# A change to a kernel

A Trainium2 kernel in raw Bass. Each change is traced through the code before it is run; then its result is given, and at the end why.

## The inputs

From the reference program:

~~~python
kernel_name = 'mk_hybrid_d1_jaxref_r8_8e816c'
~~~

The reference program's inputs, by name, type and shape:

~~~text
L0_attn_a_x: float32 [16, 256, 128]
L0_attn_a_Wq: float32 [128, 128]
L0_attn_a_bq: float32 [128]
L0_attn_a_Wk: float32 [128, 128]
L0_attn_a_bk: float32 [128]
L0_attn_a_Wv: float32 [128, 128]
L0_attn_a_bv: float32 [128]
L0_attn_a_Wo: float32 [128, 128]
L0_attn_a_bo: float32 [128]
L0_attn_a_W1: float32 [128, 512]
L0_attn_a_b1: float32 [512]
L0_attn_a_W2: float32 [512, 128]
L0_attn_a_b2: float32 [128]
L0_attn_a_g1: float32 [128]
L0_attn_a_beta1: float32 [128]
L0_attn_a_g2: float32 [128]
L0_attn_a_beta2: float32 [128]
L0_attn_b_Wq: float32 [128, 1024]
L0_attn_b_bq: float32 [1024]
L0_attn_b_Wk: float32 [128, 1024]
L0_attn_b_bk: float32 [1024]
L0_attn_b_Wv: float32 [128, 1024]
L0_attn_b_bv: float32 [1024]
L0_attn_b_Wo: float32 [1024, 128]
L0_attn_b_bo: float32 [128]
L0_ffn_Wqkv: float32 [384, 128]
L0_ffn_bqkv: float32 [384]
L0_ffn_Wo: float32 [128, 128]
L0_ffn_bo: float32 [128]
L0_ffn_g1: float32 [128]
L0_ffn_be1: float32 [128]
L0_ffn_g2: float32 [128]
L0_ffn_be2: float32 [128]
L0_ffn_Wg: float32 [8, 128]
L0_ffn_W1: float32 [8, 128, 512]
L0_ffn_b1: float32 [8, 512]
L0_ffn_W2: float32 [8, 512, 128]
L0_ffn_b2: float32 [8, 128]
~~~

## The kernel

This version passes the check below. Parts that the changes do not touch are left out, as marked.

~~~python
from contextlib import ExitStack, contextmanager
import numpy as np
import concourse.bass as bass
from concourse import mybir
F32 = mybir.dt.float32
I32 = mybir.dt.int32
U32 = mybir.dt.uint32
ALU = mybir.AluOpType
ACT = mybir.ActivationFunctionType
AX = mybir.AxisListType
P = 128
D = 128
S, B = 16, 256
T = S * B
NT = T // P
PAIRS = NT // 2
HA = 16
HM, DM = 4, 32
HB, DB = 16, 64
F = 512
FC = F // P
# ... lines 22 to 27 stand in the diff
FAR = -1e30
def pipeline(eng, n, depth, unroll, body, first):
    assert first >= depth - 1 and (n - first) % unroll == 0
    def peeled(i):
        body(i, i, lambda k: 0 <= i - k < n, lambda k: (i - k) // unroll)
    for i in range(first):
        peeled(i)
    if n > first:
        with eng.Fori(0, (n - first) // unroll) as j:
            for u in range(first, first + unroll):
                body(j * unroll + u, u, lambda k: True, lambda k: j + (u - k) // unroll)
    for i in range(n, n + depth - 1):
        peeled(i)
def after(eng, sem, count):
    if not (isinstance(count, int) and count <= 0):
        eng.wait_ge(sem, count)
def build(nc, A, out):
    ctx = ExitStack()
    with ctx:
        def sb(name, shape, dt=F32):
            return ctx.enter_context(nc.sbuf_tensor(name, shape, dt))
        def sem(name):
            return ctx.enter_context(nc.semaphore(name))
        bank = [ctx.enter_context(nc.psum_tensor(f"bank{b}", [P, 512], F32)) for b in range(4)]
        wide = ctx.enter_context(nc.psum_tensor("wide", [P, 2048], F32))
        bank += [wide[:, 512 * b:512 * (b + 1)] for b in range(4)]
# ... lines 54 to 61 stand in the diff
        half_neg = sb("half_neg", [P, 8])
# ... lines 63 to 67 left out
        lower = sb("lower", [P, P])
        ones = sb("ones", [P, P])
        rank_w = sb("rank_w", [P, E])
# ... lines 71 to 77 stand in the diff
        wa1 = sb("wa1", [P, F])
# ... lines 79 to 83 left out
        g2f, b2f = sb("g2f", [P, D]), sb("b2f", [P, D])
# ... lines 85 to 91 left out
        ident4 = ident[:, :].unsqueeze(1).to_broadcast([P, 4, P])
        wb_o = sb("wb_o", [P, HB // 2, D])
# ... lines 94 to 100 stand in the diff
        spread_m = sb("spread_m", [P, 3, 2, 6])
        rstd = sb("rstd", [P, 3, 6])
        z0 = sb("z0", [P, 3, 2, D])
        z1 = sb("z1", [P, 3, 2, D])
        zt = sb("zt", [P, 3, 2, 2 * P])
        q_t = sb("q_t", [P, 3, 2 * P])
        v_r = sb("v_r", [P, 3, 2, P + 2])
        att_t = sb("att_t", [P, 3, 2 * P])
        tmp = sb("tmp", [P, 3, 2, D])
        xout = sb("xout", [P, 3, 2, D])
        sc = sb("sc", [P, 3, 2, HM, 32])
# ... lines 112 to 135 stand in the diff
            for shape in shapes:
# ... lines 137 to 145 left out
            return cut
        wb_t, wa_raw, wa1_raw, wf_raw, wf_t, wfo_raw, row_a2, centre, fold_a, fold_f = parts(
# ... lines 148 to 161 stand in the diff
        consts_made = sem("consts_made")
        const_step = sem("const_step")
        stats_init = sem("stats_init")
        programs = {"sync": [], "gpsimd": [], "scalar": [], "vector": [], "tensor": []}
        def on(engine):
            def add(f):
                programs[engine].append(f)
                return f
            return add
        @on("gpsimd")
        def _(pool):
            nc.gpsimd.memset(zero[:, :], 0.0).then_inc(const_step, 1)
            nc.gpsimd.memset(ones[:, :], 1.0).then_inc(const_step, 1)
            nc.gpsimd.memset(spread[:, :], ROW).then_inc(const_step, 1)
            nc.gpsimd.memset(half_neg[:, :], -0.5).then_inc(const_step, 1)
            nc.gpsimd.memset(hats[:, :, :], HAT)
# ... lines 178 to 184 stand in the diff
                                               pattern=pattern, channel_multiplier=mult)
            select(ident[:, :], zero[:, :], [[-1, P]], 0, 1, ALU.not_equal, 1.0).then_inc(const_step, 1)
            select(lower[:, :], ones[:, :], [[1, P]], 0, -1, ALU.is_gt, 0.0).then_inc(const_step, 1)
# ... lines 188 to 193 left out
            nc.gpsimd.iota(steps[:, :], [[P, NT]], base=0, channel_multiplier=0,
                           allow_small_or_imprecise_dtypes=True).then_inc(const_step, 1)
            nc.gpsimd.iota(tile_no[:, :], [[1, ET]], base=0, channel_multiplier=0,
# ... lines 197 to 211 stand in the diff
            return v.rearrange("(n a) -> n a", a=1)
        X_PARTS = ((0, 2), (2, 8), (8, 16), (16, 24), (24, 32))
        x_in = [sem(f"x_in{n}") for n in range(len(X_PARTS))]
# ... lines 215 to 238 left out
        def _(sp):
            xs = a["x"].rearrange("s (h p) d -> p (s h) d", p=P)
            for n, (lo, hi) in enumerate(X_PARTS):
                sp.dma_start(xa[:, lo:hi, :], xs[:, lo:hi, :]).then_inc(x_in[n], 16)
                if n == 0:
                    for dst, src in loads_a:
# ... lines 245 to 261 stand in the diff
            dve.wait_ge(w_a_in, 16 * len(loads_a))
            dve.wait_ge(consts_made, 1)
# ... lines 264 to 267 left out
            nc.vector.tensor_scalar(fold_f[:, :], centre[:, :], col[:, 2:3], col16[:, 3:4], ALU.mult,
                                    ALU.add).then_inc(folds_made, 1)
            nc.vector.tensor_reduce(out=far[:, :], in_=blk16.rearrange("p (q c) -> p c q", q=4), axis=AX.X,
                                    op=ALU.add).then_inc(fold_step, 1)
# ... lines 272 to 277 stand in the diff
                        dst=dst, **kw)
# ... lines 279 to 283 left out
        turned = [dict(width=3 * D, turns=[(n * D, wf_raw[:, n, :], ident[:, :]) for n in range(3)], dst=wf_t[:, :]),
                  dict(width=D, turns=[(0, wfo_raw[:, :], ident[:, :])], dst=wf_o[:, :]),
                  dict(width=E, turns=[(0, wg_raw[:, :], ident[0:E, 0:E])], dst=wg_t[:, :])]
# ... lines 287 to 327 left out
        def _(pe):
            pe.wait_ge(consts_made, 1)
            pe.wait_ge(w_a_in, 16 * len(loads_a))
            pe.wait_ge(rows_made, 1)
            pe.wait_ge(folds_made, 1)
            hat_products(pe, hats_a, 0)
        @on("scalar")
        def _(act):
            hat_copies(act, hats_a, 0)
        def tile(x, n):
            return x[:, bass.ds(n, 1), :].rearrange("p a d -> p (a d)")
        def both(x, n):
            return x[:, bass.ds(n * 2, 2), :]
# ... lines 341 to 373 left out
        TT, QM, KV, ND, WO, W2B = bank[0], bank[1], bank[2], bank[3], bank[6], bank[7]
# ... lines 375 to 532 left out
                    nc.vector.tensor_tensor(att_t[:, c, :], ND[:, 0:256], den[:, c, :], ALU.mult).then_inc(g["att_t"], 1)
# ... lines 534 to 540 left out
        def _(pool):
            g = a_s
            pool.wait_ge(w_a_in, 16 * len(loads_a))
            def body(i, s, has, lap):
                c = s % 2
                made = [(g["stats2"], i - 5)] * has(6) + [(g["stats0"], i + 1)] * has(0) + [(g["stats1"], i - 2)] * has(3)
                roots(pool, c, i, 6, made, g["step"], g["rstd"])
                if has(6):
                    after(pool, g["x1"], i - 7)
                    nc.gpsimd.tensor_tensor(xres[:, c, :, :], both(xa, i - 6), b2a[:, :].unsqueeze(1).to_broadcast([P, 2, D]),
                                            ALU.add).then_inc(g["xres"], 1)
            pipeline(pool, PAIRS, A_DEPTH, 2, body, A_FIRST)
        @on("sync")
        def _(sp):
            g = a_s
            rows = x1_dram[:, :].rearrange("(h p s) d -> p h s d", p=P, s=S)
            def body(i, s, has, lap):
                if has(6):
                    sp.wait_ge(g["x1"], i - 5)
                    sp.dma_start(rows[:, :, bass.ds(i - 6, 1), :].rearrange("p h a d -> p h (a d)"),
                                 xout[:, s % 2, :, :]).then_inc(a_stored[s % 2], 16)
            pipeline(sp, PAIRS, A_DEPTH, 2, body, A_FIRST)
        @on("tensor")
        def _(pe):
            pe.wait_ge(w_o_in, 16 * len(loads_o))
            hat_products(pe, hats_f + hats_b, N_A)
        @on("scalar")
        def _(act):
            hat_copies(act, hats_f, N_A)
            act.wait_ge(a_s["x1"], PAIRS)
            hat_copies(act, hats_b, N_A + len(hats_f))
        @on("vector")
        def _(dve):
            dve.wait_ge(hat_kept, N_HATS)
            nc.vector.memset(k_x[:, :, :, :, :, :], 0.0).then_inc(off_blocks, 1)
            nc.vector.memset(p_t[:, :, :, :, :], 0.0).then_inc(off_blocks, 1)
# ... lines 577 to 590 stand in the diff
                    sp.wait_ge(sem_, count)
                rows = src_dram[:, :].rearrange("(t p) d -> p t d", p=P)
                for k in range(G_PARTS):
                    part = slice(k * NT // G_PARTS, (k + 1) * NT // G_PARTS)
                    sp.dma_start(xa[:, part, :], rows[:, part, :]).then_inc(x_back[k], 16)
            @on("tensor")
            def _(pe):
                g = m_s
                pe.wait_ge(off_blocks, 2)
                def body(i, s, has, lap):
# ... lines 601 to 641 left out
                        last.then_inc(g["v_rows"], 1)
# ... lines 643 to 649 stand in the diff
                        last.then_inc(g["gate"], 1)
                    if has(3):
                        pe.wait_ge(g["p_t"], o + i - 2)
                        pe.wait_ge(g["v"], o + i - 2)
                        after(pe, g["att_t"], o + i - 3)
                        for t in range(2):
                            for h in range(HM):
                                last = nc.tensor.matmul(AV[DM * h:DM * (h + 1), t * P:(t + 1) * P],
# ... lines 658 to 664 stand in the diff
                def body(i, s, has, lap):
                    c1, c2, c3 = ((s - k) % 3 for k in (1, 2, 3))
# ... lines 667 to 672 left out
                    if has(1):
# ... lines 674 to 681 left out
                        nc.scalar.activation(v_r[:, c1, :, 0:P], VB[:, 0:256].rearrange("p (t n) -> p t n", t=2),
                                             ACT.Copy).then_inc(g["v"], 1)
# ... lines 684 to 702 stand in the diff
                                lo = k * PAIRS // G_PARTS
                                if i == lo or (i == FIRST - 1 and lo > i):
# ... lines 705 to 712 left out
                        nc.vector.tensor_reduce(out=sums[:, c3, :], in_=p, axis=AX.X, op=ALU.add).then_inc(g["sum"], 1)
# ... lines 714 to 729 left out
                    if has(3):
                        dve.wait_ge(g["prob"], o + i - 2)
                        for q in range(4):
                            rows = slice(32 * q, 32 * q + 32)
                            last = nc.vector.transpose(
                                p_t[rows, c3, :, :, 32 * q:32 * q + 32].rearrange("p t h k -> p (t h) k"),
                                sc[rows, c3, :, :, :].rearrange("p t h k -> p (t h) k"))
                        last.then_inc(g["p_t"], 1)
# ... lines 738 to 743 stand in the diff
                                                           ALU.subtract, ALU.mult)
                        last.then_inc(g["z1"], 1)
                    if has(0):
# ... lines 747 to 773 stand in the diff
                def link(instruction):
# ... lines 775 to 873 stand in the diff
                        for m in range(FC):
# ... lines 875 to 884 left out
                    if has(2):
# ... lines 886 to 889 left out
                        for m in range(FC):
                            nc.tensor.matmul(VB[c2][:, 0:P], hid_e[:, c2, m, :], we_t[:, c2, F + m * P:F + (m + 1) * P],
# ... lines 892 to 898 stand in the diff
                def body(i, s, has, lap):
                    c, c1 = s % 3, (s - 1) % 3
# ... lines 901 to 903 left out
                    if has(1):
                        act.wait_ge(g["hid_a"], o + i)
                        nc.scalar.activation(hid_e[:, c1, 0:2, :], HA_[:, 0:256].rearrange("p (m t) -> p m t", m=2),
                                             ACT.Relu).then_inc(g["relu_a"], 1)
                    if has(0):
                        after(act, g["hid_b"], o + i - 2)
# ... lines 910 to 917 stand in the diff
                def body(i, s, has, lap):
                    c, c1 = s % 3, (s - 1) % 3
# ... lines 920 to 929 left out
                    if has(4):
                        dve.wait_ge(g["rstd"], o + i - 3)
                        nc.vector.scalar_tensor_tensor(out=tmp[:, c1, 0, :], in0=VB[c1][:, 0:P], scalar=mv[:, c1, 0:1],
                                                       in1=g2f[:, :], op0=ALU.subtract, op1=ALU.mult).then_inc(g["tmp"], 1)
                    if has(3):
                        dve.wait_ge(g["agg"], o + i - 2)
# ... lines 936 to 971 stand in the diff
                "out", "x3")}
            x_b = [sem(f"b_x_in{k}") for k in range(4)]
            b_stored = [sem(f"b_stored{k}") for k in range(3)]
            DEPTH, FIRST = 5, 7
            TB, MB, OB = bank[0], bank[1], bank[2]
# ... lines 977 to 988 stand in the diff
                        sp.wait_ge(b_s["x3"], i - 3)
                        sp.dma_start(x3_rows[:, :, bass.ds(i - 4, 1), :].rearrange("p h a d -> p h (a d)"),
                                     xout[:, (s - 4) % 3, :, :]).then_inc(b_stored[(s - 4) % 3], 16)
                pipeline(sp, PAIRS, DEPTH, 3, body, FIRST)
            @on("gpsimd")
            def _(pool):
                g = b_s
                def body(i, s, has, lap):
                    roots(pool, s % 3, i, 2, [(g["stats0"], i + 1)], g["step"], g["rstd"])
                    pool.wait_ge(g["z0"], i + 1)
                    nc.gpsimd.tensor_tensor(z1[:, s % 3, :, :], z0[:, s % 3, :, :], hats[:, :, :], ALU.add).then_inc(g["z"], 1)
                pipeline(pool, PAIRS, 1, 3, body, FIRST)
# ... lines 1001 to 1061 left out
            def _(dve):
                g = b_s
                def body(i, s, has, lap):
                    c, c1, c2 = ((s - k) % 3 for k in (0, 1, 2))
                    if has(0):
# ... lines 1067 to 1073 stand in the diff
                        after(dve, b_stored[c1], lap(4) * 16)
                        nc.vector.tensor_tensor(xout[:, c1, :, :], OB[:, 0:256].rearrange("p (t d) -> p t d", t=2),
# ... lines 1076 to 1081 left out
                    if has(2):
                        dve.wait_ge(g["u"], i * 2 - 2)
                        nc.vector.tensor_copy(u_sb[:, c2, 1024:2048], wide[:, 1024:2048]).then_inc(g["u_b"], 1)
                pipeline(dve, PAIRS, DEPTH, 3, body, FIRST)
# ... lines 1086 to 1103 stand in the diff
            for stage in programs["sync"]:
                stage(eng)
        @block.gpsimd
        def _(eng):
            for stage in programs["gpsimd"]:
                stage(eng)
        @block.scalar
        def _(eng):
            for stage in programs["scalar"]:
                stage(eng)
        @block.vector
        def _(eng):
            for stage in programs["vector"]:
                stage(eng)
        @block.tensor
        def _(eng):
            for stage in programs["tensor"]:
                stage(eng)
# ... lines 1122 to 1133 left out
~~~

## The check

Each version is built for the chip and then run in the instruction-level simulator with its race detector on. The run must end, and the outputs must be finite and agree with the reference within bounds. A version can fail by a data race, a semaphore race, a deadlock, NaN or inf, wrong values, a read of memory that it has not written, or a refusal by the build. The simulator fills memory that was never written with NaN and refuses most reads of bytes that still belong to an earlier tile. The race detector takes semaphore waits and drains, with what follows from them, as order. Queue order serves between TensorE's matmuls and transposes, except in the row-tile case below; on another engine it does not order a compute instruction's write after an earlier compute instruction's read, whatever the distance. It also counts as data races, when nothing orders them, two engines on one PSUM bank and 32-partition quadrant, reads included; two matmuls from different row tiles of one tiling mode into one bank and quadrant; and two Pool instructions in which different Q7 cores both read or both write the same 16 partitions, the cores being counted from each operand's start partition. A wait on an engine's compute instruction covers its earlier compute instructions. Most reads of SBUF or PSUM bytes last written under another tensor's name are refused, padding included.

## Change 1, to the kernel above

~~~diff
--- before.py
+++ after.py
@@ -22,6 +22,8 @@
 E = 8
 ET = (T + E * (P - 1)) // P
 EW = F + F + D
+ROOM = T + P
+PAY = 2 * D + 1
 HAT = 0.125
 ROW = 1.0 / (D * HAT)
 EPS = 1e-5
@@ -54,8 +56,7 @@
         x1_dram = nc.dram_tensor("x1_dram", [T, D], F32)
         x2_dram = nc.dram_tensor("x2_dram", [T, D], F32)
         x3_dram = nc.dram_tensor("x3_dram", [T, D], F32)
-        sorted_dram = [nc.dram_tensor(f"sorted{n}_dram", [ET * P, D], F32) for n in range(2)]
-        moved_dram = [nc.dram_tensor(f"moved{n}_dram", [ET * P, D], F32) for n in range(2)]
+        sorted_dram = [nc.dram_tensor(f"sorted{n}_dram", [E * ROOM, PAY], F32) for n in range(2)]
         ident = sb("ident", [P, P])
         zero = sb("zero", [P, P])
         spread = sb("spread", [1, P])
@@ -71,7 +72,12 @@
         upto = sb("upto", [P, E, E])
         steps = sb("steps", [P, NT])
         tile_no = sb("tile_no", [P, ET])
-        resets = sb("resets", [P, E * NT])
+        rooms = sb("rooms", [P, E])
+        rooms_row = sb("rooms_row", [P, E])
+        reached = sb("reached", [P, 7])
+        b_low = sb("b_low", [P, 1])
+        token_f = sb("token_f", [P, NT])
+        token = sb("token", [P, NT], U32)
         wa_qkv = sb("wa_qkv", [P, 3 * D])
         wa_o = sb("wa_o", [P, D])
         ra0 = sb("ra0", [P, D])
@@ -94,7 +100,6 @@
         qk_t = sb("qk_t", [P, HB, D])
         vo = sb("vo", [P, HB, D])
         xa = sb("xa", [P, NT, D])
-        z1_all = sb("z1_all", [P, NT, D])
         stats = sb("stats", [P, 3, 6, 6])
         both_m = sb("both_m", [P, 3, 2, 6])
         mean = sb("mean", [P, 3, 2, 6])
@@ -112,24 +117,32 @@
         mx = sb("mx", [P, 3, 2 * HM])
         sums = sb("sums", [P, 3, 2 * HM])
         inv = sb("inv", [P, 3, 2 * HM])
-        logit = sb("logit", [P, NT, E])
-        cnt = sb("cnt", [P, E])
-        tot = sb("tot", [P, 2 * E])
+        best = sb("best", [P, 2])
+        seen = sb("seen", [P, 2, E])
+        hot = sb("hot", [P, 3, 2, E])
+        gone = sb("gone", [P, 3, 2, E])
+        place = sb("place", [P, 2, E])
+        pos = sb("pos", [P, 3, 2], U32)
+        room_end = sb("room_end", [P, E])
+        pad_at = sb("pad_at", [P, E], I32)
         n_tiles = sb("n_tiles", [P, E])
         ends = sb("ends", [P, E])
-        base = sb("base", [P, E])
-        pos_f = sb("pos_f", [P, NT])
-        pos = sb("pos", [P, NT], U32)
+        skip = sb("skip", [P, E])
+        last_tile = sb("last_tile", [P, 1])
+        tile_of = sb("tile_of", [P, ET])
         owner_f = sb("owner_f", [P, ET])
         owner = sb("owner", [P, ET], I32)
+        first_f = sb("first_f", [P, ET])
+        first_row = sb("first_row", [P, ET], I32)
+        dest = sb("dest", [P, 3, 1], U32)
         var_e = sb("var_e", [P, 3, 1])
         mv = sb("mv", [P, 3, 2])
-        zs = sb("zs", [P, 3, D])
         gram = sb("gram", [P, 3, P])
         m_sb = sb("m_sb", [P, 3, D])
         early = sb("early", [P, 6144])
         late = sb("late", [P, 6144])
         rows_f = sb("rows_f", [P, 2048])
+        rows_e = sb("rows_e", [P, E * F])
         hid_f = sb("hid_f", [P, 2048])
         def parts(whole, *shapes):
             at, cut = 0, []
@@ -148,14 +161,14 @@
             early, (3, HB // 2, D), (3 * D,), (F,), (3, D), (3 * D,), (D,), (D + F + D,), (P,), (P,), (P,))
         wb_raw, row_b = parts(late, (3, HB * DB), (3 * HB * DB,))
         row_b2, row_f, row_bo, row_a = (r[0:1] for r in parts(rows_f, (E * D,), (4 * D,), (D,), (3 * D,)))
-        row_b1 = z1_all[0:1, :, :].rearrange("p t d -> p (t d)")
+        row_b1 = rows_e[0:1, :]
         row_b, row_a2 = row_b[0:1], row_a2[0:1]
         k_r, exp_q, exp_k, kv, den, xres = parts(
             early[:, 0:3072], (2, 2, P), (2, 2 * P), (2, 2, P), (2, 2, P), (2, 2 * P), (2, 2, D))
         hid, = parts(hid_f, (2, FC, 2 * P))
         k_x, p_t = parts(early, (3, 2, 4, HM, 32), (3, 2, HM, P))
-        we_t, hot, hot_inc, over, place, seen, owner_m, best, ends_m = parts(
-            late, (3, EW), (E, NT), (E, NT), (E, NT), (E, NT), (NT, E), (ET, E), (NT,), (E, E))
+        we_t, over, owner_m, skip_m, ends_m = parts(late, (3, EW), (E, NT), (ET, E), (ET, E), (E, E))
+        pay, zs = parts(rows_e, (3, 2, PAY), (6, PAY))
         hid_e, = parts(hid_f, (3, FC, P))
         u_sb, = parts(late, (3, HB * D))
         blk16 = att_t[:, 0, 0:P]
@@ -178,7 +191,8 @@
             nc.gpsimd.memset(minus1[:, :], -1.0)
             nc.gpsimd.memset(half[:, :, :], 0.5)
             nc.gpsimd.memset(stats[:, :, :, :], 1.0).then_inc(stats_init, 1)
-            nc.gpsimd.memset(resets[:, :], 1.0).then_inc(const_step, 1)
+            nc.gpsimd.iota(rooms[:, :], [[ROOM, E]], base=0, channel_multiplier=0,
+                           allow_small_or_imprecise_dtypes=True).then_inc(const_step, 1)
             pool.wait_ge(const_step, 5)
             def select(out_, in_, pattern, base, mult, op, fill):
                 return nc.gpsimd.affine_select(out=out_, in_=in_, compare_op=op, fill=fill, base=base,
@@ -197,15 +211,17 @@
                            allow_small_or_imprecise_dtypes=True).then_inc(const_step, 1)
             select(upto[:, :, :], ones[:, 0:E * E].rearrange("p (e f) -> p e f", e=E), [[1, E], [-1, E]], 0, 0,
                    ALU.is_ge, 0.0).then_inc(const_step, 1)
-            nc.gpsimd.memset(resets[:, :].rearrange("p (e t) -> p e t", e=E)[:, :, 0], 0.0).then_inc(const_step, 1)
+            select(rooms_row[:, :], rooms[:, :], [[0, E]], 0, -1, ALU.is_ge, 0.0).then_inc(const_step, 1)
             select(blk16, ones[:, :], [[-16, 8], [0, 16]], 0, 1, ALU.is_ge, 0.0).then_inc(const_step, 1)
             pool.wait_ge(const_step, 16)
             select(blk16, blk16, [[16, 8], [0, 16]], 15, -1, ALU.is_ge, 0.0).then_inc(const_step, 1)
-            pool.wait_ge(const_step, 17)
+            select(reached[:, :], ones[:, 0:7], [[-16, 7]], -16, 1, ALU.is_ge, 0.0).then_inc(const_step, 1)
+            nc.gpsimd.iota(token_f[:, :], [[P // 16, NT]], base=0, channel_multiplier=B,
+                           allow_small_or_imprecise_dtypes=True).then_inc(const_step, 1)
+            pool.wait_ge(const_step, 19)
             nc.gpsimd.memset(z0[0:1, 0, 0, 0:1], 0.0).then_inc(consts_made, 1)
         w_a_in = sem("w_a_in")
         w_o_in = sem("w_o_in")
-        zeros_out = sem("zeros_out")
         def row(v):
             return v.rearrange("(a n) -> a n", a=1)
         def column(v):
@@ -245,17 +261,13 @@
                         sp.dma_start(dst, src).then_inc(w_a_in, 16)
             for dst, src in loads_o:
                 sp.dma_start(dst, src).then_inc(w_o_in, 16)
-            sp.wait_ge(consts_made, 1)
-            for d in sorted_dram:
-                for t in range(ET):
-                    sp.dma_start(d[t * P:(t + 1) * P, :], zero[:, :]).then_inc(zeros_out, 16)
-        ZEROS = 16 * 2 * ET
         rows_made = sem("rows_made")
         fold_step = sem("fold_step")
         folds_made = sem("folds_made")
         hat_done = sem("hat_done")
         hat_kept = sem("hat_kept")
         ones_col = sem("ones_col")
+        tokens_made = sem("tokens_made")
         off_blocks = sem("off_blocks")
         @on("vector")
         def _(dve):
@@ -272,6 +284,11 @@
             dve.wait_ge(fold_step, 2)
             nc.vector.tensor_scalar(far[:, :], far[:, :], -1.0, -FAR, ALU.add, ALU.mult).then_inc(fold_step, 1)
             nc.vector.memset(v_r[:, :, :, P:P + 1], 1.0).then_inc(ones_col, 1)
+            nc.vector.tensor_reduce(out=b_low[:, :], in_=reached[:, :], axis=AX.X, op=ALU.add).then_inc(fold_step, 1)
+            dve.wait_ge(fold_step, 4)
+            nc.vector.tensor_scalar_mul(b_low[:, :], b_low[:, :], 1.0 - 16 * B).then_inc(fold_step, 1)
+            dve.wait_ge(fold_step, 5)
+            nc.vector.tensor_scalar(token[:, :], token_f[:, :], b_low[:, 0:1], None, ALU.add).then_inc(tokens_made, 1)
         HAT_BANK = (4, 5)
         def hat(width, lhsT, rhs, bias, dst, **kw):
             return dict(width=width, parts=[(0, width, [(lhsT, rhs)] + ([(spread[:, :], bias)] if bias is not None else []))],
@@ -577,14 +594,19 @@
         G_PARTS = 4
         m_s = {k: sem("m_" + k) for k in (
             "stats0", "stats1", "step", "rstd", "z0", "z1", "turned", "zt", "qk", "kx", "v_rows", "v", "s",
-            "masked", "max", "centred", "exp", "sum", "inv", "prob", "p_t", "att", "att_t", "wo", "gate", "logit",
-            "kept")}
+            "masked", "max", "centred", "exp", "sum", "inv", "prob", "p_t", "att", "att_t", "wo", "gate", "gate_read",
+            "best", "seen", "ranked", "first", "gone0", "hot", "rank", "placed", "pos", "pay_z", "pay_x", "pay_t")}
+        sorted_ = [sem(f"m_sorted{k}") for k in range(3)]
         x_back = [sem(f"m_x{k}") for k in range(G_PARTS)]
+        totals, cleared = sem("m_totals"), sem("m_cleared")
+        LAST = (PAIRS - 1) % 3
         M_BODIES = PAIRS + 4
         def attention_block(n, src_dram, stored_before):
             o, ob = n * PAIRS, n * M_BODIES
-            DEPTH, FIRST = 6, 7
-            TT, QK, VB, SB, WO, AV, GB = (bank[k] for k in range(7))
+            DEPTH, FIRST = 8, 7
+            TT, QK, VB, SB, WO, AV, GB, RB = (bank[k] for k in range(8))
+            def laps(k):
+                return 32 * n * len(range(k, PAIRS, 3))
             @on("sync")
             def _(sp):
                 for sem_, count in stored_before:
@@ -643,7 +665,7 @@
                     if has(5):
                         if not has(1):
                             pe.wait_ge(g["zt"], ob + i)
-                        after(pe, g["logit"], o + i - 5)
+                        after(pe, g["gate_read"], o + i - 5)
                         for t in range(2):
                             last = nc.tensor.matmul(GB[:, t * E:(t + 1) * E], zt[:, c1, 1, t * P:(t + 1) * P], wg[:, :],
                                                     start=True, stop=True)
@@ -658,7 +680,19 @@
                                                         v_r[:, c3, t, DM * h:DM * (h + 1)], p_t[:, c3, t, h, :],
                                                         start=True, stop=True)
                         last.then_inc(g["att"], 1)
-                pipeline(pe, PAIRS, DEPTH, 3, body, FIRST)
+                    if has(6):
+                        c = s % 3
+                        pe.wait_ge(g["hot"], o + i - 5)
+                        after(pe, g["placed"], o + i - 6)
+                        for t in range(2):
+                            cut = slice(t * E, (t + 1) * E)
+                            nc.tensor.matmul(RB[:, cut], lower[:, :], hot[:, c, t, :], start=True, stop=False)
+                            last = nc.tensor.matmul(RB[:, cut], ones[:, :], gone[:, c, t, :], start=False, stop=True)
+                        last.then_inc(g["rank"], 1)
+                pipeline(pe, PAIRS, DEPTH - 1, 3, body, FIRST)
+                pe.wait_ge(g["placed"], o + PAIRS)
+                nc.tensor.matmul(RB[:, 0:E], ones[:, :], gone[:, LAST, 1, :], start=True, stop=False)
+                nc.tensor.matmul(RB[:, 0:E], ones[:, :], hot[:, LAST, 1, :], start=False, stop=True).then_inc(totals, 1)
             @on("scalar")
             def _(act):
                 g = m_s
@@ -684,19 +718,53 @@
                     if has(2):
                         act.wait_ge(g["centred"], o + i - 1)
                         nc.scalar.activation(sc[:, c2, :, :, :], sc[:, c2, :, :, :], ACT.Exp).then_inc(g["exp"], 1)
-                    if has(5):
-                        act.wait_ge(g["gate"], o + i - 4)
-                        nc.scalar.activation(logit[:, bass.ds(i * 2 - 10, 2), :],
-                                             GB[:, 0:2 * E].rearrange("p (t e) -> p t e", t=2), ACT.Copy).then_inc(g["logit"], 1)
+                    if has(6):
+                        after(act, sorted_[s % 3], lap(6) * 32 + laps(s % 3))
+                        nc.scalar.activation(pay[:, s % 3, :, 0:D], z1[:, s % 3, :, :], ACT.Copy).then_inc(g["pay_z"], 1)
                     if has(3):
                         act.wait_ge(g["att"], o + i - 2)
                         nc.scalar.activation(att_t[:, c3, :], AV[:, 0:256], ACT.Copy).then_inc(g["att_t"], 1)
-                pipeline(act, PAIRS, DEPTH, 3, body, FIRST)
+                pipeline(act, PAIRS, DEPTH - 1, 3, body, FIRST)
             @on("vector")
             def _(dve):
                 g = m_s
                 def body(i, s, has, lap):
-                    c, c2, c3, c4 = ((s - k) % 3 for k in (0, 2, 3, 4))
+                    c, c1, c2, c3, c4 = ((s - k) % 3 for k in (0, 1, 2, 3, 4))
+                    if has(6):
+                        dve.wait_ge(g["gate"], o + i - 5)
+                        logits = GB[:, 0:2 * E].rearrange("p (t e) -> p t e", t=2)
+                        weight = rank_w[:, :].unsqueeze(1).to_broadcast([P, 2, E])
+                        nc.vector.tensor_reduce(out=best[:, :], in_=logits, axis=AX.X, op=ALU.max).then_inc(g["best"], 1)
+                        dve.wait_ge(g["best"], 2 * o + i * 2 - 11)
+                        nc.vector.tensor_tensor(seen[:, :, :], logits, best[:, :].unsqueeze(2).to_broadcast([P, 2, E]),
+                                                ALU.is_ge).then_inc(g["gate_read"], 1)
+                        dve.wait_ge(g["gate_read"], o + i - 5)
+                        nc.vector.tensor_tensor(seen[:, :, :], seen[:, :, :], weight, ALU.mult).then_inc(g["seen"], 1)
+                    if has(7):
+                        dve.wait_ge(g["rank"], o + i - 6)
+                        nc.vector.tensor_tensor(place[:, :, :], RB[:, 0:2 * E].rearrange("p (t e) -> p t e", t=2),
+                                                hot[:, c1, :, :], ALU.mult).then_inc(g["placed"], 1)
+                    if has(6):
+                        dve.wait_ge(g["seen"], o + i - 5)
+                        nc.vector.tensor_reduce(out=best[:, :], in_=seen[:, :, :], axis=AX.X, op=ALU.max).then_inc(g["best"], 1)
+                    if has(7):
+                        dve.wait_ge(g["placed"], o + i - 6)
+                        after(dve, sorted_[c1], lap(7) * 32 + laps(c1))
+                        nc.vector.tensor_reduce(out=pos[:, c1, :], in_=place[:, :, :], axis=AX.X,
+                                                op=ALU.max).then_inc(g["pos"], 1)
+                    if has(6):
+                        dve.wait_ge(g["best"], 2 * o + i * 2 - 10)
+                        nc.vector.tensor_tensor(hot[:, c, :, :], weight, best[:, :].unsqueeze(2).to_broadcast([P, 2, E]),
+                                                ALU.is_equal).then_inc(g["first"], 1)
+                        nc.vector.tensor_tensor(gone[:, c, 0, :], gone[:, c1, 1, :], hot[:, c1, 1, :],
+                                                ALU.add).then_inc(g["gone0"], 1)
+                        after(dve, sorted_[c], lap(6) * 32 + laps(c))
+                        nc.vector.tensor_copy(pay[:, c, :, 2 * D:].rearrange("p t a -> p (t a)").bitcast(U32),
+                                              token[:, bass.ds(i * 2 - 12, 2)]).then_inc(g["pay_t"], 1)
+                        dve.wait_ge(g["first"], o + i - 5)
+                        dve.wait_ge(g["gone0"], o + i - 5)
+                        nc.vector.tensor_tensor(gone[:, c, 1, :], gone[:, c, 0, :], hot[:, c, 0, :],
+                                                ALU.add).then_inc(g["hot"], 1)
                     if has(0):
                         if isinstance(i, int):
                             for k in range(G_PARTS):
@@ -738,6 +806,7 @@
                     if has(0) or has(4):
                         dve.wait_ge(g["rstd"], ob + i + 1)
                     if has(4):
+                        after(dve, g["pay_z"], o + i - 6)
                         for t in range(2):
                             last = nc.vector.tensor_scalar(z1[:, (s - 4) % 3, t, :], WO[:, t * P:(t + 1) * P],
                                                            mean[:, c, 0, 2 + t:3 + t], rstd[:, c, 2 + t:3 + t],
@@ -747,27 +816,38 @@
                         for t in range(2):
                             last = normalise(z0[:, c, t, :], tile(xa, i * 2 + t), c, t)
                         last.then_inc(g["z0"], 1)
+                if n > 0:
+                    dve.wait_ge(totals, n)
+                else:
+                    dve.wait_ge(tokens_made, 1)
+                nc.vector.memset(hot[:, 2, 1, :], 0.0).then_inc(cleared, 1)
+                nc.vector.tensor_copy(gone[:, 2, 1, :], rooms_row[:, :]).then_inc(cleared, 1)
+                dve.wait_ge(cleared, 2 * n + 2)
                 pipeline(dve, PAIRS, DEPTH, 3, body, FIRST)
             @on("gpsimd")
             def _(pool):
                 g = m_s
                 def body(i, s, has, lap):
                     made = [(g["stats0"], o + i + 1)] * has(0) + [(g["stats1"], o + i - 3)] * has(4)
-                    roots(pool, s % 3, ob + i, 4, made, g["step"], g["rstd"])
-                    if has(4):
-                        pool.wait_ge(g["z1"], o + i - 3)
-                        nc.gpsimd.tensor_copy(both(z1_all, i - 4), z1[:, (s - 4) % 3, :, :]).then_inc(g["kept"], 1)
-                pipeline(pool, PAIRS, DEPTH - 1, 3, body, FIRST)
-        r_step, counted, offsets, placed, owned = (sem("r_" + k) for k in (
-            "step", "counted", "offsets", "placed", "owned"))
-        R_STEPS = 18
-        def routing(n):
-            RB = bank[7]
-            @on("tensor")
-            def _(pe):
-                pe.wait_ge(counted, n + 1)
-                nc.tensor.matmul(RB[:, 0:E], lower[:, :], cnt[:, :], start=True, stop=True)
-                nc.tensor.matmul(RB[:, E:2 * E], ones[:, :], cnt[:, :], start=True, stop=True).then_inc(offsets, 1)
+                    if has(0) or has(4):
+                        roots(pool, s % 3, ob + i, 4, made, g["step"], g["rstd"])
+                    if has(7):
+                        for made in ("pay_z", "pay_x", "pay_t", "pos"):
+                            pool.wait_ge(g[made], o + i - 6)
+                    if has(6):
+                        after(pool, sorted_[s % 3], lap(6) * 32 + laps(s % 3))
+                        nc.gpsimd.tensor_tensor(pay[:, s % 3, :, D:2 * D], both(xa, i - 6),
+                                                b2f[:, :].unsqueeze(1).to_broadcast([P, 2, D]), ALU.add).then_inc(g["pay_x"], 1)
+                    if has(7):
+                        c = (s - 7) % 3
+                        for t in range(2):
+                            nc.gpsimd.indirect_dma_start(
+                                sorted_dram[n][:, :], bass.IndirectOffsetOnAxis(ap=pos[:, c, t:t + 1], axis=0),
+                                pay[:, c, t, :], None).then_inc(sorted_[c], 16)
+                pipeline(pool, PAIRS, DEPTH, 3, body, FIRST)
+        r_step, padded_at, tabled, padded = (sem("r_" + k) for k in ("step", "padded_at", "tabled", "padded"))
+        R_STEPS = 14
+        def table(n):
             @on("vector")
             def _(dve):
                 made = [n * R_STEPS]
@@ -775,99 +855,91 @@
                     made[0] += 1
                     instruction.then_inc(r_step, 1)
                     dve.wait_ge(r_step, made[0])
-                def over_t(x):
-                    return x.unsqueeze(2).to_broadcast([P, E, NT])
-                dve.wait_ge(m_s["logit"], (n + 1) * PAIRS)
-                link(nc.vector.tensor_reduce(out=best[:, :], in_=logit[:, :, :], axis=AX.X, op=ALU.max))
-                link(nc.vector.tensor_tensor(seen[:, :, :], logit[:, :, :], best.unsqueeze(2).to_broadcast([P, NT, E]),
-                                             ALU.is_ge))
-                link(nc.vector.tensor_tensor(seen[:, :, :], seen[:, :, :], rank_w[:, :].unsqueeze(1).to_broadcast([P, NT, E]),
-                                             ALU.mult))
-                link(nc.vector.tensor_reduce(out=best[:, :], in_=seen[:, :, :], axis=AX.X, op=ALU.max))
-                link(nc.vector.tensor_tensor(hot[:, :, :], over_t(rank_w[:, :]), best.unsqueeze(1).to_broadcast([P, E, NT]),
-                                             ALU.is_equal))
-                nc.vector.tensor_reduce(out=cnt[:, :], in_=hot[:, :, :], axis=AX.X, op=ALU.add).then_inc(counted, 1)
-                nc.vector.tensor_tensor_scan(hot_inc.rearrange("p e t -> p (e t)"), resets[:, :],
-                                             hot.rearrange("p e t -> p (e t)"), 0.0, ALU.mult, ALU.add)
-                dve.wait_ge(offsets, n + 1)
-                link(nc.vector.tensor_copy(tot[:, :], RB[:, 0:2 * E]))
-                before, total = tot[:, 0:E], tot[:, E:2 * E]
-                link(nc.vector.tensor_tensor(over[:, :, :], over_t(total), steps[:, :].unsqueeze(1).to_broadcast([P, E, NT]),
-                                             ALU.is_gt))
+                def over_j(x):
+                    return x.unsqueeze(1).to_broadcast([P, ET, E])
+                dve.wait_ge(totals, n + 1)
+                link(nc.vector.tensor_copy(room_end[:, :], bank[7][:, 0:E]))
+                nc.vector.tensor_copy(pad_at[:, :], room_end[:, :]).then_inc(padded_at, 1)
+                link(nc.vector.tensor_tensor(room_end[:, :], room_end[:, :], rooms[:, :], ALU.subtract))
+                link(nc.vector.tensor_tensor(over[:, :, :], room_end[:, :].unsqueeze(2).to_broadcast([P, E, NT]),
+                                             steps[:, :].unsqueeze(1).to_broadcast([P, E, NT]), ALU.is_gt))
                 link(nc.vector.tensor_reduce(out=n_tiles[:, :], in_=over[:, :, :], axis=AX.X, op=ALU.add))
                 link(nc.vector.tensor_tensor(ends_m[:, :, :], upto[:, :, :], n_tiles[:, :].unsqueeze(1).to_broadcast([P, E, E]),
                                              ALU.mult))
                 link(nc.vector.tensor_reduce(out=ends[:, :], in_=ends_m[:, :, :], axis=AX.X, op=ALU.add))
-                link(nc.vector.tensor_tensor(base[:, :], ends[:, :], n_tiles[:, :], ALU.subtract))
-                link(nc.vector.scalar_tensor_tensor(out=base[:, :], in0=base[:, :], scalar=float(P), in1=before,
-                                                    op0=ALU.mult, op1=ALU.add))
-                link(nc.vector.tensor_scalar_add(base[:, :], base[:, :], -1.0))
-                link(nc.vector.tensor_tensor(place[:, :, :], hot_inc[:, :, :], over_t(base[:, :]), ALU.add))
-                link(nc.vector.tensor_tensor(place[:, :, :], place[:, :, :], hot[:, :, :], ALU.mult))
-                link(nc.vector.tensor_reduce(out=pos_f[:, :], in_=place.rearrange("p e t -> p t e"), axis=AX.X, op=ALU.add))
-                nc.vector.tensor_copy(pos[:, :], pos_f[:, :]).then_inc(placed, 1)
-                link(nc.vector.tensor_tensor(owner_m[:, :, :], tile_no[:, :].unsqueeze(2).to_broadcast([P, ET, E]),
-                                             ends[:, :].unsqueeze(1).to_broadcast([P, ET, E]), ALU.is_ge))
+                link(nc.vector.tensor_scalar_add(last_tile[:, :], ends[:, E - 1:E], -1.0))
+                link(nc.vector.tensor_scalar(tile_of[:, :], tile_no[:, :], last_tile[:, 0:1], None, ALU.min))
+                link(nc.vector.tensor_tensor(owner_m[:, :, :], tile_of[:, :].unsqueeze(2).to_broadcast([P, ET, E]),
+                                             over_j(ends[:, :]), ALU.is_ge))
                 link(nc.vector.tensor_reduce(out=owner_f[:, :], in_=owner_m[:, :, :], axis=AX.X, op=ALU.add))
-                nc.vector.tensor_scalar_min(owner[:, :], owner_f[:, :], float(E - 1)).then_inc(owned, 1)
+                nc.vector.tensor_copy(owner[:, :], owner_f[:, :]).then_inc(tabled, 1)
+                link(nc.vector.tensor_scalar(skip[:, :], n_tiles[:, :], float(-P), float(ROOM), ALU.mult, ALU.add))
+                link(nc.vector.tensor_tensor(skip_m[:, :, :], owner_m[:, :, :], over_j(skip[:, :]), ALU.mult))
+                link(nc.vector.tensor_reduce(out=first_f[:, :], in_=skip_m[:, :, :], axis=AX.X, op=ALU.add))
+                link(nc.vector.scalar_tensor_tensor(out=first_f[:, :], in0=tile_of[:, :], scalar=float(P),
+                                                    in1=first_f[:, :], op0=ALU.mult, op1=ALU.add))
+                nc.vector.tensor_copy(first_row[:, :], first_f[:, :]).then_inc(tabled, 1)
                 assert made[0] == (n + 1) * R_STEPS, made
+            @on("sync")
+            def _(sp):
+                for k in range(3):
+                    sp.wait_ge(sorted_[k], 32 * (n + 1) * len(range(k, PAIRS, 3)))
+                sp.wait_ge(padded_at, n + 1)
+                for e in range(E):
+                    at = sp.value_load(pad_at[0:1, e:e + 1], min_val=e * ROOM, max_val=e * ROOM + T)
+                    sp.dma_start(sorted_dram[n][bass.ds(at, P), :],
+                                 sorted_dram[n][e * ROOM:e * ROOM + 1, :].to_broadcast([P, PAY])).then_inc(padded, 16)
         e_s = {k: sem("e_" + k) for k in (
-            "scattered", "turned", "zt", "w1", "w2", "hid_a", "hid_b", "relu_a", "relu_b", "v", "stats", "agg", "var",
-            "rstd", "tmp", "y")}
-        loaded = [sem(f"e_loaded{k}") for k in range(3)]
-        stored = [sem(f"e_stored{k}") for k in range(3)]
-        back = [sem(f"e_back{k}") for k in range(NT // 4)]
-        def experts(n):
+            "turned", "zt", "w1", "w2", "hid_a", "hid_b", "relu_a", "relu_b", "v", "stats", "agg", "var",
+            "rstd", "tmp", "dest", "y")}
+        loaded = [sem(f"e_loaded{k}") for k in range(6)]
+        stored = [sem(f"e_stored{k}") for k in range(6)]
+        def stored_times(k, n):
+            return 16 * n * len(range(k, ET, 6))
+        def experts(n, target):
             o = n * ET
-            laps = 16 * n * (ET // 3)
-            DEPTH, FIRST = 5, 6
+            DEPTH, FIRST = 6, 9
             TB, HA_, HB_ = bank[0], bank[1], bank[2]
             VB = [bank[3], bank[4], bank[5]]
             @on("gpsimd")
             def _(pool):
                 g = e_s
-                pool.wait_ge(m_s["kept"], (n + 1) * PAIRS)
-                pool.wait_ge(placed, n + 1)
-                if n == 0:
-                    pool.wait_ge(zeros_out, ZEROS)
-                for t in range(NT):
-                    nc.gpsimd.indirect_dma_start(
-                        sorted_dram[n][:, :], bass.IndirectOffsetOnAxis(ap=pos[:, t:t + 1], axis=0),
-                        z1_all[:, t, :], None).then_inc(g["scattered"], 16)
-                def body(i, s, has, lap):
+                def body(i, s, has, lap):
+                    if has(6):
+                        pool.wait_ge(stored[s % 6], lap(6) * 16 + (stored_times(s % 6, n) + 16))
+                    if has(5):
+                        pool.wait_ge(g["y"], o + i - 4)
+                        pool.wait_ge(g["dest"], o + i - 4)
                     if has(3):
                         pool.wait_ge(g["var"], o + i - 2)
                         nc.gpsimd.tensor_tensor(rstd[:, s % 3, 0:1], var_e[:, s % 3, :], half_neg[:, 0:1],
                                                 ALU.pow).then_inc(g["rstd"], 1)
-                pipeline(pool, ET, DEPTH - 1, 3, body, FIRST)
-                for k in range(3):
-                    pool.wait_ge(stored[k], laps + 16 * (ET // 3))
-                for t in range(NT):
-                    nc.gpsimd.indirect_dma_start(
-                        z1_all[:, t, :], None, moved_dram[n][:, :],
-                        bass.IndirectOffsetOnAxis(ap=pos[:, t:t + 1], axis=0)).then_inc(back[t // 4], 16)
+                    if has(5):
+                        c = (s - 5) % 3
+                        nc.gpsimd.indirect_dma_start(
+                            target, bass.IndirectOffsetOnAxis(ap=dest[:, c, :], axis=0), xout[:, c, 0, :],
+                            None).then_inc(stored[(s - 5) % 6], 16)
+                pipeline(pool, ET, DEPTH, 6, body, FIRST)
             @on("sync")
             def _(sp):
                 g = e_s
-                sp.wait_ge(g["scattered"], (n + 1) * 16 * NT)
-                def body(i, s, has, lap):
-                    if has(0):
-                        after(sp, g["turned"], o + i - 2)
-                        sp.dma_start(zs[:, s % 3, :], sorted_dram[n][bass.ds(i * P, P), :]).then_inc(loaded[s % 3], 16)
-                    if has(6):
-                        sp.wait_ge(g["y"], o + i - 5)
-                        sp.dma_start(moved_dram[n][bass.ds(i * P - 6 * P, P), :], xout[:, s % 3, 0, :])\
-                            .then_inc(stored[s % 3], 16)
-                pipeline(sp, ET, DEPTH + 2, 3, body, FIRST)
+                sp.wait_ge(padded, (n + 1) * 16 * E)
+                sp.wait_ge(tabled, (n + 1) * 2)
+                def body(i, s, has, lap):
+                    after(sp, g["y"], o + i - 5)
+                    after(sp, g["dest"], o + i - 5)
+                    at = sp.value_load(first_row[0:1, bass.ds(i, 1)], min_val=0, max_val=E * ROOM - P)
+                    sp.dma_start(zs[:, s % 6, :], sorted_dram[n][bass.ds(at, P), :]).then_inc(loaded[s % 6], 16)
+                pipeline(sp, ET, 1, 6, body, FIRST)
             @on("tensor")
             def _(pe):
                 g = e_s
                 def body(i, s, has, lap):
                     c, c1, c2 = s % 3, (s - 1) % 3, (s - 2) % 3
                     if has(0):
-                        pe.wait_ge(loaded[c], lap(0) * 16 + (laps + 16))
+                        pe.wait_ge(loaded[s % 6], lap(0) * 16 + (stored_times(s % 6, n) + 16))
                         after(pe, g["zt"], o + i)
-                        nc.tensor.transpose(TB[:, 0:P], zs[:, c, :], ident[:, :]).then_inc(g["turned"], 1)
+                        nc.tensor.transpose(TB[:, 0:P], zs[:, s % 6, 0:D], ident[:, :]).then_inc(g["turned"], 1)
                     if has(1):
                         pe.wait_ge(g["zt"], o + i)
                         pe.wait_ge(g["w1"], o + i)
@@ -892,7 +964,7 @@
                                              start=(m == 0), stop=False)
                         nc.tensor.matmul(VB[c2][:, 0:P], zt[:, c2, 0, 0:P], we_t[:, c2, 2 * F:], start=False,
                                          stop=True).then_inc(g["v"], 1)
-                pipeline(pe, ET, DEPTH - 2, 3, body, FIRST)
+                pipeline(pe, ET, 3, 6, body, FIRST)
             @on("scalar")
             def _(act):
                 g = e_s
@@ -910,8 +982,8 @@
                         e = act.value_load(owner[0:1, bass.ds(i, 1)], min_val=0, max_val=E - 1)
                         nc.scalar.activation(we_t[:, c, 0:F], we[:, bass.ds(e, 1), 0:F].rearrange("p a n -> p (a n)"),
                                              ACT.Copy).then_inc(g["w1"], 1)
-                act.wait_ge(owned, n + 1)
-                pipeline(act, ET, 2, 3, body, FIRST)
+                act.wait_ge(tabled, n * 2 + 1)
+                pipeline(act, ET, 2, 6, body, FIRST)
             @on("vector")
             def _(dve):
                 g = e_s
@@ -936,36 +1008,20 @@
                         nc.vector.tensor_scalar_add(var_e[:, c, :], mv[:, c, 1:2], EPS).then_inc(g["var"], 1)
                     if has(4):
                         dve.wait_ge(g["tmp"], o + i - 3)
-                        after(dve, stored[c1], lap(4) * 16 + laps)
+                        if has(7):
+                            dve.wait_ge(stored[(s - 7) % 6], lap(7) * 16 + (stored_times((s - 7) % 6, n) + 16))
+                        row = zs[:, (s - 4) % 6, :]
+                        nc.vector.tensor_copy(dest[:, c1, :], row[:, 2 * D:].bitcast(U32)).then_inc(g["dest"], 1)
                         nc.vector.scalar_tensor_tensor(out=xout[:, c1, 0, :], in0=tmp[:, c1, 0, :],
-                                                       scalar=rstd[:, c1, 0:1], in1=b2f[:, :], op0=ALU.mult,
+                                                       scalar=rstd[:, c1, 0:1], in1=row[:, D:2 * D], op0=ALU.mult,
                                                        op1=ALU.add).then_inc(g["y"], 1)
                     if has(0):
                         after(dve, g["v"], o + i - 2)
                         e = dve.value_load(owner[0:1, bass.ds(i, 1)], min_val=0, max_val=E - 1)
                         nc.vector.tensor_copy(we_t[:, c, F:], we[:, bass.ds(e, 1), F:].rearrange("p a n -> p (a n)"))\
                             .then_inc(g["w2"], 1)
-                dve.wait_ge(owned, n + 1)
-                pipeline(dve, ET, DEPTH, 3, body, FIRST)
-        summed, f_stored = sem("f_summed"), sem("f_stored")
-        def finish(n, store):
-            @on("vector")
-            def _(dve):
-                for k in range(NT // 4):
-                    four = slice(4 * k, 4 * k + 4)
-                    dve.wait_ge(back[k], 64 * (n + 1))
-                    nc.vector.tensor_tensor(xa[:, four, :], xa[:, four, :], z1_all[:, four, :], ALU.add).then_inc(summed, 1)
-            @on("sync")
-            def _(sp):
-                for k in range(NT // 4):
-                    sp.wait_ge(summed, n * (NT // 4) + k + 1)
-                    store(sp, k, f_stored)
-        def to_x2(sp, k, signal):
-            four = slice(4 * k, 4 * k + 4)
-            sp.dma_start(x2_dram[:, :].rearrange("(t p) d -> p t d", p=P)[:, four, :], xa[:, four, :]).then_inc(signal, 16)
-        def to_out(sp, k, signal):
-            for t in range(4 * k, 4 * k + 4):
-                sp.dma_start(out[:, 8 * t:8 * t + 8, :].rearrange("s b d -> b s d"), xa[:, t, :]).then_inc(signal, 16)
+                dve.wait_ge(tabled, n * 2 + 1)
+                pipeline(dve, ET, 5, 6, body, FIRST)
         def block_b():
             b_s = {k: sem("b_" + k) for k in (
                 "stats0", "step", "rstd", "z0", "z", "turned", "zt", "gram", "gram_kept", "u", "u_a", "u_b", "m", "m_kept",
@@ -977,12 +1033,11 @@
             G_COLS = slice(256, 384)
             @on("sync")
             def _(sp):
-                sp.wait_ge(f_stored, 16 * (NT // 4))
-                rows = x2_dram[:, :].rearrange("(h p s) d -> p h s d", p=P, s=S)
+                for k in range(6):
+                    sp.wait_ge(stored[k], stored_times(k, 1))
+                rows = x2_dram[:, :].rearrange("(t p) d -> p t d", p=P)
                 for k in range(4):
-                    for h in range(2):
-                        sp.dma_start(xa[:, 8 * k:8 * k + 8, :].rearrange("p (s h) d -> p h s d", h=2)[:, h, :, :],
-                                     rows[:, h, 4 * k:4 * k + 4, :]).then_inc(x_b[k], 16)
+                    sp.dma_start(xa[:, 8 * k:8 * k + 8, :], rows[:, 8 * k:8 * k + 8, :]).then_inc(x_b[k], 16)
                 x3_rows = x3_dram[:, :].rearrange("(h p s) d -> p h s d", p=P, s=S)
                 def body(i, s, has, lap):
                     if has(4):
@@ -1067,7 +1122,7 @@
                         if isinstance(i, int):
                             for k in range(4):
                                 if i == 4 * k or (i == FIRST - 1 and 4 * k > i):
-                                    dve.wait_ge(x_b[k], 32)
+                                    dve.wait_ge(x_b[k], 16)
                         bn([tile(xa, i * 2), tile(xa, i * 2 + 1)], c, 0, g["stats0"])
                     if has(4):
                         dve.wait_ge(g["out"], i - 3)
@@ -1086,18 +1141,16 @@
             return [(b_stored[k], 16 * len(range(k, PAIRS, 3))) for k in range(3)]
         a_done = [(s_, 16 * (PAIRS // 2)) for s_ in a_stored]
         attention_block(0, x1_dram, a_done)
-        routing(0)
-        experts(0)
-        finish(0, to_x2)
+        table(0)
+        experts(0, x2_dram[:, :])
         x3_done = block_b()
         attention_block(1, x3_dram, x3_done)
-        routing(1)
-        experts(1)
-        finish(1, to_out)
+        table(1)
+        experts(1, out[:, :, :].rearrange("s b d -> (s b) d"))
         @on("sync")
         def _(sp):
-            sp.wait_ge(zeros_out, ZEROS)
-            sp.wait_ge(f_stored, 16 * (NT // 4) + 16 * NT)
+            for k in range(6):
+                sp.wait_ge(stored[k], stored_times(k, 2))
         block = ctx.enter_context(nc.Block())
         @block.sync
         def _(eng):
~~~

### Trace

1. Hunks in order.
 - Constants: ROOM = 4224, PAY = 257.
 - DRAM: `sorted_dram` becomes [33792, 257]; `moved_dram` goes.
 - SBUF: `resets`, `z1_all`, `logit`, `cnt`, `tot`, `base`, `pos_f` go. `rooms`, `rooms_row`, `reached`, `b_low`, `token_f`, `token`, `best`, `seen`, `hot`, `gone`, `place`, `pos` (now [P, 3, 2]), `room_end`, `pad_at`, `skip`, `last_tile`, `tile_of`, `first_f`, `first_row`, `dest` and `rows_e` come. `pay` and `zs` are cut from `rows_e`, `skip_m` from `late`.
 - Pool setup: iotas and selects, `const_step` up to 19. The zeroing DMAs and `zeros_out` go.
 - Vector setup: `b_low` and `token`, `fold_step` 4 and 5.
 - Attention: ranking moves into the pipeline (depth 8, bank 7 as RB), with payload building and scatters on `sorted_`.
 - `routing` becomes `table`, with padding DMAs. `experts` unrolls by 6 and scatters to `target`. `finish` goes.
 - Block B reloads x2 contiguously, one DMA per part; the final waits use `stored`.

2. Sizes. `rows_e` holds 4096 words, `pay` takes 3*2*257 = 1542 and `zs` 6*257 = 1542, so 3084 fit. ET = 5112 // 128 = 39. `late` holds 3456 + 256 + 312 + 312 + 64 = 4400 of 6144. `rows_e` replaces the equal `z1_all`, so space barely moves.

3. Token numbers. `reached` sums to h = p // 16. `token_f` = 8t + 256p and `b_low` = h*(1 - 4096), so with p = 16h + s the token is 256s + 8t + h. The attention row t*128 + p is (8t + h)*16 + s, so b = 8t + h, and 256s + b is the flat (s b) row of `out`. Block B reads row (2s + h')*128 + p from x2, which is again s*256 + b. The layouts agree. The Vector chain waits `fold_step` 4, then 5, and `tokens_made` before use.

4. Pipeline trips. Attention: 16 - 7 = 9 divides by 3; depth 8 needs first >= 7. Experts: 39 - 9 = 30 divides by 6. `M_BODIES` = 20 matches bodies 0..19, now guarded by `if has(0) or has(4)`.

5. Ranking on Vector: is `best` rewritten while still read? At i = 6 the first reduce makes `best` 1 (the wait is 2*6 - 11 = 1) and the second makes 2 (wait 2). The `seen` read is closed by the `gate_read` wait, the `hot` read by `first`. `place` is rewritten at body i after the `pos` reduce of body i-1. That reduce is older than the instructions behind `first` and `gone0`, both waited for in body i-1, which covers it, body 22 included.

6. `hot`/`gone` slots: pair i-6 overwrites pair i-9, whose rank matmul was waited for in body i-2 (`rank` o+i-8). The seed slot 2 is cleared and waited for with `cleared` 2n+2; for n = 1 the `totals` wait comes first. Pair 0 reads c1 = 2, so the seed is the right one.

7. Bank 7: each rank group closes before the second `start=True`, so clearing the bits harms nothing (the Trainium skill's PSUM page clears bits, not data). `after(pe, g["placed"], o + i - 6)` orders PE's write behind the Vector read. The totals matmuls wait `placed` o + 16, and LAST = 0 is pair 15's slot. Could this cycle? PE's body i-1 needs `hot` of pair i-7 from Vector's body i-1; Vector's body i then needs that rank. No cycle.

8. `pay` slots: `lap(6) * 32 + laps(s % 3)` at i = 9 is 32, both scatters of pair 0, issued in Pool's body 7. The next scatters on that semaphore need this pair's `pay_z`, `pay_x`, `pay_t` and `pos`, so no partial count can stand in. z1's rewrite waits `pay_z` o+i-6, which is pair i-7. The ScalarE read of `z1` leans on `zt` lines that are left out.

9. `table(0)` on Vector, where `link` issues first and waits afterwards:
 - `link(nc.vector.tensor_copy(room_end[:, :], bank[7][:, 0:E]))`: r_step 1, waited for.
 - `nc.vector.tensor_copy(pad_at[:, :], room_end[:, :]).then_inc(padded_at, 1)`: reads `room_end`, not linked.
 - `link(nc.vector.tensor_tensor(room_end[:, :], room_end[:, :], rooms[:, :], ALU.subtract))`: writes `room_end`.
 Does anything order that write behind the `pad_at` read? The wait for r_step 1 precedes the read, and the wait for r_step 2 follows the write. `padded_at` is waited for only on sync, before `value_load`. No drain stands between the two. Queue order on Vector does not order a write after an earlier read under the stated check. The same 8 columns on all 128 partitions are involved, so this is an unordered pair on every schedule, in both blocks.

10. Is it the same kind as other unlinked ops there? The `owner` copy reads `owner_f`, next rewritten in the second block after many waits. The `first_row` copy ends the table. Only `room_end` is rewritten at once.

11. Padding and experts. Each expert's first row is copied to count..count+127; that assumes no expert is empty, likely with 4096 tokens. Padded tokens repeat across tiles, so could scatters collide? Pool waits `stored` of tile i-6 before issuing tile i-5, so they are serial, and repeats carry the same values. `zs` reload waits `y` and `dest` of tile i-6. `xout` slot reuse waits the scatter of tile i-7, three tiles before tile i-4. These close.

12. Build risks: `tensor_reduce` with max into U32 `pos`, and the merge of a size-1 axis in `pay[..., 2*D:]`. Max accumulates nothing and the axis is trivial; the printed lines show no refusal.

13. Weighing: the one fault found is the write-after-read on `room_end`, met in `table(0)` on every schedule. The values would probably be right, yet the detector should report it. A data race is forecast, with a builder refusal as the lesser risk.

Verdict before the run: it fails with a data race (chance of passing: 7 in 100).

### Result

The version passed the check.

## Why change 1 passed

A near version failed with a data race:

~~~text
RaceCondition: Single-core race (core 0)
WRITE(x2_dram) without proper synchronization with prior op WRITE(x2_dram) that updates e_stored5 to 16, but this WRITE only waited on e_stored5 >= 0. Both are SDMA packets (numbered per (queue, engine) ring, over the whole run, in the order their producers registered them): prior is packet #37 on SWDGE queue 0 (qPoolDynamic) engine 0; current is packets on SWDGE queue 0 (qPoolDynamic) engines 8,9,10,11,12,13,14,15 (#38 on engine 0): one is a single packet on engine 0 and the other is sprayed over several engines, of which that one is not known to move, alone, the bytes both touch, so no ring  [cut]
[cut]
~~~

From that version to this one:

~~~diff
--- before.py
+++ after.py
@@ -906,4 +906,6 @@
                 g = e_s
                 def body(i, s, has, lap):
+                    if has(6):
+                        pool.wait_ge(stored[s % 6], lap(6) * 16 + (stored_times(s % 6, n) + 16))
                     if has(5):
                         pool.wait_ge(g["y"], o + i - 4)
@@ -926,4 +928,5 @@
                 def body(i, s, has, lap):
                     after(sp, g["y"], o + i - 5)
+                    after(sp, g["dest"], o + i - 5)
                     at = sp.value_load(first_row[0:1, bass.ds(i, 1)], min_val=0, max_val=E * ROOM - P)
                     sp.dma_start(zs[:, s % 6, :], sorted_dram[n][bass.ds(at, P), :]).then_inc(loaded[s % 6], 16)
~~~

The likeliest place to break is the experts' scatter into `target`. Tiles share destination rows: rows padded with an expert's first row repeat that token's `dest`, and tiles clamped by `last_tile` repeat a whole tile. Two scatters in flight could therefore write one row. The Trainium skill's DMA page says two DMAs through one engine or queue are not ordered, and that only the full 16 of the completion semaphore means the data landed.

The line that orders them is `pool.wait_ge(stored[s % 6], lap(6) * 16 + (stored_times(s % 6, n) + 16))`. Body i waits there for the scatter of tile i-6 before it issues tile i-5. For n = 0, body 11 waits for 16 on `stored[5]`, tile 5, and then issues tile 6. At most one scatter is outstanding.

The near version lacked it. Its message names two writes of `x2_dram`, the prior one raising `e_stored5` to 16, while the later had waited only for 0. The prior one is tile 5's scatter, the first to raise `stored[5]`; the message does not name the later tile. The added `after(sp, g["dest"], o + i - 5)` is not what that message concerns. Vector issues the `dest` copy before the instruction that raises `y`, so by the check's rule the `y` wait already covers it.

On a chip. No chip run of this version is shown, and a pass in the simulator leaves that open.

The trace in hindsight. Step 9 made the forecast wrong. It took `nc.vector.tensor_copy(pad_at[:, :], room_end[:, :])` followed by the in-place subtract into `room_end` as a certain reported race. The program order it read is right: no printed wait stands between the two, and the check's text would call the pair unordered. Yet the run reported nothing, and neither the code nor a message says why the detector accepts it. The step assumed that the stated sentence settles this pair on every schedule. One check was missing: the subtract itself reads `room_end` over the same elements it writes, and whether that form is judged as a plain later write was never asked. Step 13 then ranked it as near certain.

The second doubt, a builder refusal in step 12, is absent: this version built. Step 11 did find the real risk and the closing line, and its counts stand.

To carry over. When a staged gather and store is replaced by direct scatters whose tiles may repeat a destination row, check that each scatter waits for the full completion count of the one before it, since the queue does not order them.
